# A change to a kernel

A Trainium2 kernel in raw Bass. Each change is traced through the code before it is run; then its result is given, and at the end why.

## The inputs

From the reference program:

~~~python
kernel_name = 'mk_vit_tower_postln_d2_tok_img768_r4_273c7a'
~~~

The reference program's inputs, by name, type and shape:

~~~text
x: float32 [32, 3, 64, 64]
L0_tok_W_proj: float32 [192, 768]
L0_tok_b_proj: float32 [192]
L0_tok_g_in: float32 [768]
L0_tok_g_out: float32 [192]
L0_attn_Wq: float32 [192, 192]
L0_attn_bq: float32 [192]
L0_attn_Wk: float32 [192, 192]
L0_attn_bk: float32 [192]
L0_attn_Wv: float32 [192, 192]
L0_attn_bv: float32 [192]
L0_attn_Aq: float32 [2, 192]
L0_attn_Bq: float32 [192, 2]
L0_attn_Ak: float32 [2, 192]
L0_attn_Bk: float32 [192, 2]
L0_attn_Av: float32 [2, 192]
L0_attn_Bv: float32 [192, 2]
L0_attn_Wo: float32 [192, 192]
L0_attn_bo: float32 [192]
L0_attn_Wg: float32 [8, 16]
L0_attn_bg: float32 [8]
L0_attn_gru_const: float32 [1, 12, 1, 1]
L0_attn_rel_embed: float32 [80, 12]
L0_ffn_ln_gamma: float32 [192]
L0_ffn_ln_beta: float32 [192]
L0_ffn_router_w: float32 [192, 8]
L0_ffn_w1: float32 [8, 192, 768]
L0_ffn_w2: float32 [8, 768, 192]
L1_attn_time_maa_x: float32 [1, 1, 192]
L1_attn_time_maa_w: float32 [1, 1, 192]
L1_attn_time_maa_k: float32 [1, 1, 192]
L1_attn_time_maa_v: float32 [1, 1, 192]
L1_attn_time_maa_r: float32 [1, 1, 192]
L1_attn_time_maa_g: float32 [1, 1, 192]
L1_attn_maa_w1: float32 [192, 160]
L1_attn_maa_w2: float32 [5, 32, 192]
L1_attn_time_decay: float32 [1, 1, 192]
L1_attn_decay_w1: float32 [192, 64]
L1_attn_decay_w2: float32 [64, 192]
L1_attn_lucid_temp: float32 [1, 12, 1, 1]
L1_attn_Wr: float32 [192, 192]
L1_attn_Wk: float32 [192, 192]
L1_attn_Wv: float32 [192, 192]
L1_attn_Wg: float32 [192, 192]
L1_attn_Wo: float32 [192, 192]
L1_attn_ln_w: float32 [192]
L1_attn_ln_b: float32 [192]
L1_ffn_gate_w: float32 [192, 8]
L1_ffn_gate_b: float32 [8]
L1_ffn_w1: float32 [8, 192, 768]
L1_ffn_b1: float32 [8, 768]
L1_ffn_w2: float32 [8, 768, 192]
L1_ffn_b2: float32 [8, 192]
~~~

## The kernel

This version passes the check below. Parts that the changes do not touch are left out, as marked.

~~~python
from contextlib import ExitStack
from itertools import chain
import numpy as np
import concourse.bass as bass
from concourse import mybir
F32 = mybir.dt.float32
I32 = mybir.dt.int32
U32 = mybir.dt.uint32
ALU = mybir.AluOpType
ACT = mybir.ActivationFunctionType
AX = mybir.AxisListType
BATCH, T, D, HEADS, HD = 32, 16, 192, 12, 16
TOK = BATCH * T
TILES, HALVES = TOK // 128, 2
HT = TOK // HALVES
BLK = HT // 32
PATCH_DIM, PCH = 768, 6
NEXP, DFF, FCH = 8, 768, 6
D1 = D - 128
SYS = 96
WCOLS = DFF + DFF // 2 + FCH * D
MIX = 5
MIX_ORDER = (1, 2, 0, 3, 4)
RMS_EPS, LN_EPS, GN_EPS = 1e-5, 1e-5, 64e-5
MASKED = -1e30
ARENA = 6610
# ... lines 27 to 32 left out
CONST, NCONST = _columns(
# ... lines 34 to 36 left out
ROW, NROW = _columns(
    ("b_proj", D), ("g_out", D), ("ln_gamma", D), ("ln_beta", D), ("ln_w", D), ("ln_b", D),
    ("gru", HEADS), ("lucid", HEADS), ("gate_b", NEXP), ("bg", 8))
TOKP, NTOKP = _columns(("w", PCH * D), ("gin", PCH))
# ... lines 41 to 45 left out
def vit_tower_kernel(nc, consts, rows, x_t, tok_pack, att0_pack, lora_pack, att1_pack, w_l0, w_l1,
                     p_dram, s_dram, out):
    ctx = ExitStack()
    with ctx:
        def sb(name, shape, dt=F32):
            return ctx.enter_context(nc.sbuf_tensor(name, shape, dt))
        def sem(name):
            return ctx.enter_context(nc.semaphore(name))
        bank = [ctx.enter_context(nc.psum_tensor(f"bank{i}", [128, 512], F32)) for i in range(8)]
        arena = sb("arena", [128, ARENA])
        used = [0, 0]
        def shared(layer, shape):
            n = int(np.prod(shape[1:]))
            at = used[layer]
            used[layer] += n
            assert used[layer] <= ARENA, (layer, used)
            names = " ".join(f"a{i}" for i in range(len(shape) - 1))
            ap = arena[0:shape[0], at:at + n]
            if len(shape) == 2:
                return ap
            return ap.rearrange(f"p ({names}) -> p {names}", **{f"a{i}": k for i, k in enumerate(shape[1:])})
        scratch = sb("scratch", [128, 3, BLK * HEADS * 32])
# ... lines 68 to 76 left out
        def c(name, p=128):
            a, n = CONST[name]
            return con[0:p, a:a + n]
        def r(name):
            a, n = ROW[name]
            return row[:, a:a + n]
        def col(tile_, table, name, p=128):
            a, n = table[name]
            return tile_[0:p, a:a + n]
# ... lines 86 to 104 left out
        b2 = col(att1, ATT1, "b2", 8)
        h0 = sb("h0", [128, TILES, D])
        h1 = sb("h1", [128, TILES, D])
        h2 = sb("h2", [128, TILES, D])
        h3 = h0
        acc = sb("acc", [128, TILES, D])
        pre = sb("pre", [128, TILES, D])
        xffn = pre
# ... lines 113 to 123 left out
        ss = sb("ss", [128, 2, 4])
# ... lines 125 to 140 left out
        ct0 = sb("ct0", [128, HT])
        ct1 = sb("ct1", [128, HT])
# ... lines 143 to 148 left out
        gts = sb("gts", [128, TILES, NEXP])
        gts_t = sb("gts_t", [8, 2, 128])
        hid = scratch[:, 2, :].rearrange("p (a j n) -> p a j n", a=2, j=FCH)
        ysc = sb("ysc", [128, 2, 2, D])
        dx0 = shared(1, [128, HT])
        dx1 = shared(1, [D1, HT])
        xx0 = shared(1, [128, HT])
        xx1 = shared(1, [D1, HT])
# ... lines 157 to 183 left out
        pmat = pv[:, :, :, 0:T]
        temp = sb("temp", [128, 3, HEADS])
        sysm = sysm_all[0:SYS]
        prod = scratch[0:SYS, 0, 0:2 * T * (T + HD)].rearrange("p (i t k) -> p i t k", i=2, t=T)
        piv = sb("piv", [SYS, 2])
        gsum = sb("gsum", [128, 24])
        gsq = sb("gsq", [128, 2, D])
# ... lines 191 to 203 left out
        S = {n: sem(n) for n in names}
        ld_x = [sem(f"ld_x{ch}") for ch in range(PCH)]
        ld_w = [[sem(f"ld_w{l}_{e}") for e in range(NEXP)] for l in range(2)]
        order = ["tok1", "tok2", "a0_0", "f0_0", "a0_1", "f0_1", "h2_0", "gn_0", "h3_0", "h2_1",
                 "out_0", "gn_1", "h3_1", "out_1"]
        width = {"tok1": 4, "tok2": 4, "gn_0": 24, "gn_1": 24}
        bx, by, bz = bank[5], bank[6], bank[7]
        def place(copy, dst, quadrants, done):
            src = vals[:].rearrange("p i (g j k) -> p i g j k", g=3, j=4)
            for j in quadrants:
                for b in range(4):
                    copy(dst[32 * j:32 * j + 32, b::4, :, j, :], src[32 * b:32 * b + 32, :, :, j, :]).then_inc(done, 1)
        def run(*steps):
            for _ in chain(*steps):
                pass
        def wait_slots(n):
            for _ in range(n):
                yield
        block = ctx.enter_context(nc.Block())
        def units(m):
            return (3 * (m + 1) + 1) // 2
        def bc(ap, axis, n):
            a = ap.unsqueeze(axis)
            shape = list(a.shape)
            shape[axis] = n
            return a.broadcast_to(shape)
        @block.sync
        def _(sp):
            sp.dma_start(tokp[:], tok_pack).then_inc(S["ld_tok"], 16)
            for ch in range(PCH):
                sp.dma_start(xt[:, ch, :], x_t[:, ch * TOK:(ch + 1) * TOK]).then_inc(ld_x[ch], 16)
            for e in range(NEXP):
                sp.dma_start(wexp[:, e, :], w_l0[e]).then_inc(ld_w[0][e], 16)
            for s in range(HALVES):
                for i in range(2):
                    sp.wait_ge(S["v_ready"], s + 1)
                    sp.wait_ge(S["p_mat"], 2 * s + i + 1)
                    sp.dma_start(p_dram[2 * s + i].rearrange("h p k -> p h k"), pv[:, i]).then_inc(S["st_p"], 16)
                sp.wait_ge(S["st_p"], 32 * (s + 1))
                for i in range(2):
                    src = p_dram[2 * s + i].rearrange("h (b t) k -> (h b) t k", t=T)
                    sp.dma_start(sysm[:, i], src).then_inc(S["ld_g"], 16)
                sp.wait_ge(S["solved"], s + 1)
                for i in range(2):
                    dst = s_dram[2 * s + i].rearrange("h (b t) k -> (h b) t k", t=T)
                    sp.dma_start(dst, sysm[:, i, :, T:]).then_inc(S["st_s"], 16)
                sp.wait_ge(S["st_s"], 32 * (s + 1))
                for i in range(2):
                    sp.dma_start(vals[:, i].rearrange("p (h k) -> p h k", h=HEADS),
                                 s_dram[2 * s + i].rearrange("h p k -> p h k")).then_inc(S["ld_s"], 16)
            for s in range(HALVES):
                sp.wait_ge(S["out_ready"], s + 1)
                for i in range(2):
                    t = 2 * s + i
                    sp.dma_start(out[t], pre[:, t, :]).then_inc(S["st_out"], 16)
            sp.wait_ge(S["st_out"], 16 * TILES)
        @block.tensor
        def _(pe):
# ... lines 262 to 294 left out
            def transpose_half(src, s, dst):
                for i in range(2):
                    t = 2 * s + i
                    nc.tensor.transpose(dst[:, i * 128:(i + 1) * 128], src[:, t, 0:128], c("ident"))
                    tail = src[:, t, 128:D]
                    last = nc.tensor.transpose(dst[0:D1, HT + i * 128:HT + (i + 1) * 128], tail, c("ident"))
                return last
# ... lines 302 to 342 left out
                        last = nc.tensor.transpose(bk[:, g * 128:(g + 1) * 128], p[:, g * 128:(g + 1) * 128], c("ident"))
# ... lines 344 to 362 left out
                yield
            def route(l, s):
                n = 2 * l + s
                if l == 0:
                    pe.wait_ge(S["x_ready"], s + 1)
                else:
                    pe.wait_ge(S["h3_ready"], s + 1)
                if n == 0:
                    pe.wait_ge(S["ld_att1"], 16)
                transpose_half(xffn if l == 0 else h3, s, by).then_inc(S["ff_tr"], 1)
                yield
                pe.wait_ge(S["ff_ft"], 3 * (n + 1))
                for i in range(2):
                    o = bz[:, i * NEXP:(i + 1) * NEXP]
                    mm(o, f0[1 + 2 * l][:, s, i * 128:(i + 1) * 128], router[l][:, 0, :], start=True, stop=False)
                    last = mm(o, f1[1 + 2 * l][0:D1, s, i * 128:(i + 1) * 128], router[l][0:D1, 1, :],
                              start=False, stop=True)
                last.then_inc(S["ff_lg"], 1)
                yield
                if l:
                    pe.wait_ge(S["gts_ready"], n + 1)
                    for i in range(2):
                        last = nc.tensor.transpose(bx[0:NEXP, i * 128:(i + 1) * 128], gts[:, 2 * s + i, :], c("ident"))
                    last.then_inc(S["gt_tr"], 1)
                    pe.wait_ge(S["gt_ev"], s + 1)
                    for i in range(2):
                        last = mm(by[:, i * D:(i + 1) * D], gts_t[:, i, :], b2, start=True, stop=True)
                    last.then_inc(S["b2_mm"], 1)
            def up(l, s, e):
                ph = 2 * l + s
                pe.wait_ge(ld_w[l][e], 16)
                fa, fb = f0[1 + 2 * l][:, s, :], f1[1 + 2 * l][:, s, :]
                for jp in range(3):
                    n = (ph * NEXP + e) * 3 + jp
                    if n >= 4 and n % 2 == 0:
                        pe.wait_ge(S["h_act"], 2 * (n // 2 - 1))
                    outs = [bank[2 * (n // 2 % 2) + a][:, (n % 2) * HT:(n % 2 + 1) * HT] for a in range(2)]
                    for a in range(2):
                        j = 2 * jp + a
                        mm(outs[a], wexp[:, e, j * 128:(j + 1) * 128], fa, start=True, stop=False)
                    for a in range(2):
                        o = DFF + jp * 128
                        last = mm(outs[a], wexp[64 * a:64 * a + 64, e, o:o + 128], fb[64 * a:64 * a + 64, :],
                                  start=False, stop=True)
                    if n % 2:
                        last.then_inc(S["h_mm"], 1)
# ... lines 409 to 419 left out
            def experts(l, s, between=()):
                pe.wait_ge(S["acc_init"], 2 * l + s + 1)
                between = iter(between)
                for e in range(NEXP):
                    up(l, s, e)
                    next(between, None)
                    if e:
                        down(l, s, e - 1)
                        next(between, None)
                down(l, s, NEXP - 1)
                for _ in between:
                    pass
# ... lines 432 to 523 left out
                        last = nc.tensor.transpose(bk[:, g * 128:(g + 1) * 128], a[:, g * 128:(g + 1) * 128], c("ident"))
# ... lines 525 to 533 left out
                              start=True, stop=True)
                return last
            def post1(s):
                pe.wait_ge(S["at_ready"], 2 * (s + 1))
                pe.wait_ge(S["x_placed"], 16 * (s + 1))
                for i in range(2):
                    for b in range(4):
                        n = 4 * i + b
                        for g in range(3):
                            last = mm(bz[32 * b:32 * b + 32, i * D + g * 64:i * D + (g + 1) * 64],
                                      atr[:, i, g, 32 * b:32 * b + 32], vx1[:, n, g].rearrange("p h k -> p (h k)"),
                                      start=True, stop=True)
                last.then_inc(S["a1_y"], 1)
                yield
                pe.wait_ge(S["gn_ready"], s + 1)
                transpose_half(gsq, 0, bx).then_inc(S["a1_ytr"], 1)
                yield
                pe.wait_ge(S["yt_ready"], 2 * (s + 1))
                for i in range(2):
                    o = bz[:, i * D:(i + 1) * D]
                    mm(o, ct0[:, i * 128:(i + 1) * 128], wo1[:, 0, :], start=True, stop=False)
                    last = mm(o, ct1[0:D1, i * 128:(i + 1) * 128], wo1[0:D1, 1, :], start=False, stop=True)
                last.then_inc(S["a1_wo"], 1)
                yield
            tokens()
            composites()
            run(attention0(0), route(0, 0))
            experts(0, 0, chain(attention0(1), wait_slots(1), route(0, 1)))
            experts(0, 1, pre1(0))
            run(post1(0), route(1, 0))
            experts(1, 0, pre1(1))
            run(post1(1), route(1, 1))
            experts(1, 1)
        @block.scalar
        def _(act):
            count = [0]
            def link(ins):
                count[0] += 1
                ins.then_inc(S["act_chain"], 1)
                act.wait_ge(S["act_chain"], count[0])
# ... lines 574 to 587 left out
            def copy_ft(n, s, src, ready, got, inc, full=False):
                act.wait_ge(S[ready], got)
                f(f0[n][:, s, :], src[:, 0:HT], ACT.Copy).then_inc(S[inc], 1)
                f(f1[n][0:D1, s, :], src[0:D1, HT:2 * HT], ACT.Copy).then_inc(S[inc], 1)
                if full:
                    f(f1[n][D1:128, s, :], src[0:D1, HT:2 * HT], ACT.Copy).then_inc(S[inc], 1)
            def attention0(s):
                copy_ft(0, s, bx, "a0_tr", s + 1, "a0_ft")
                yield
                act.wait_ge(S["a0_q"], s + 1)
                f(q0, by[:, 0:HT], ACT.Copy).then_inc(S["q_ready"], 1)
                f(q1, by[0:D1, HT:], ACT.Copy).then_inc(S["q_ready"], 1)
                act.wait_ge(S["gate_in"], s + 1)
                f(vals[:].rearrange("p i k -> p (i k)"), bx[:, 0:2 * D], ACT.Copy).then_inc(S["v_out"], 1)
                g = gates0[:].rearrange("p i h a -> p (i h a)")
                f(g, g, ACT.Exp, scale=-1.0).then_inc(S["gate_exp"], 1)
                yield
                act.wait_ge(S["v_out"], s + 1)
                act.wait_ge(S["vx_zero"], 1)
                place(lambda o, x: f(o, x, ACT.Copy), vx, (0, 1), S["v_placed"])
                yield
                for i, bk in enumerate((bx, by)):
                    act.wait_ge(S["s_shift"], 2 * s + i + 1)
                    p = prob[:, i].rearrange("p h k -> p (h k)")
                    f(p, p, ACT.Exp).then_inc(S["s_exp"], 1)
                    if i:
                        act.wait_ge(S["a0_pt"], 2 * s + 1)
                        f(ptr[:, 0].rearrange("p g k -> p (g k)"), bx[:, 0:384], ACT.Copy).then_inc(S["pt_ready"], 1)
                    yield
                act.wait_ge(S["a0_pt"], 2 * s + 2)
                f(ptr[:, 1].rearrange("p g k -> p (g k)"), by[:, 0:384], ACT.Copy).then_inc(S["pt_ready"], 1)
                act.wait_ge(S["a0_ctx"], s + 1)
                f(ct0[:], bz[:, 0:HT], ACT.Copy).then_inc(S["ct_ready"], 1)
                f(ct1[0:D1, :], bz[0:D1, HT:], ACT.Copy).then_inc(S["ct_ready"], 1)
                yield
            def route(l, s):
                n = 2 * l + s
                copy_ft(1 + 2 * l, s, by, "ff_tr", n + 1, "ff_ft", full=True)
                yield
                act.wait_ge(S["top_in"], n + 1)
                f(topd[:, :, 1:2], topd[:, :, 0:1], ACT.Exp).then_inc(S["top_exp"], 1)
                yield
                if l:
                    act.wait_ge(S["gt_tr"], s + 1)
                    f(gts_t[:].rearrange("p i k -> p (i k)"), bx[0:NEXP, 0:256], ACT.Copy).then_inc(S["gt_ev"], 1)
            def up(l, s, u):
                u += (2 * l + s) * 12
                m = (2 * u + 1) // 3
                if m >= 2:
                    act.wait_ge(S["y_mm"], m - 1)
                act.wait_ge(S["h_mm"], u + 1)
                chunks = hid.rearrange("p a j n -> p (a j) n")
                for a in range(2):
                    src = bank[2 * (u % 2) + a]
                    if l == 0:
                        at = 4 * (u % 3) + a
                        f(chunks[:, at:at + 3:2, :], src[:].rearrange("p (j n) -> p j n", j=2), ACT.Silu)\
                            .then_inc(S["h_act"], 1)
                    else:
                        for j in range(2):
                            ch = 4 * u + a + 2 * j
                            ins = f(chunks[:, ch % 12, :], src[:, j * HT:(j + 1) * HT], ACT.Gelu,
                                    bias=b1[:, ch % (NEXP * FCH):ch % (NEXP * FCH) + 1])
                        ins.then_inc(S["h_act"], 1)
# ... lines 652 to 662 left out
            def experts(l, s, between=()):
                act.wait_ge(S["gts_ready"], 2 * l + s + 1)
                between = iter(between)
                done = 0
                for e in range(NEXP):
                    while done < 3 * (e + 1) // 2:
                        up(l, s, done)
                        done += 1
                    next(between, None)
                    if e:
                        down(l, s, e - 1)
                        next(between, None)
                down(l, s, NEXP - 1)
                for _ in between:
                    pass
# ... lines 678 to 731 left out
                f(sg[:].rearrange("p i k -> p (i k)"), sg[:].rearrange("p i k -> p (i k)"), ACT.Silu)\
                    .then_inc(S["g_ready"], 1)
            def post1(s):
                act.wait_ge(S["ld_s"], 32 * (s + 1))
                place(lambda o, x: f(o, x, ACT.Copy), vx1, (0, 1), S["x_placed"])
                act.wait_ge(S["y_in"], s + 1)
                f(gsq[:].rearrange("p i k -> p (i k)"), pre[:, 2 * s:2 * s + 2, :].rearrange("p i k -> p (i k)"),
                  ACT.Square).then_inc(S["y_sq"], 1)
                yield
                act.wait_ge(S["a1_ytr"], s + 1)
                f(ct0[:], bx[:, 0:HT], ACT.Copy).then_inc(S["yt_ready"], 1)
                f(ct1[0:D1, :], bx[0:D1, HT:], ACT.Copy).then_inc(S["yt_ready"], 1)
                yield
                yield
            loads()
            tokens()
            temperature()
            run(attention0(0), route(0, 0))
            experts(0, 0, chain(attention0(1), wait_slots(2), route(0, 1)))
            experts(0, 1, pre1(0))
            run(post1(0), route(1, 0))
            experts(1, 0, pre1(1))
            run(post1(1), route(1, 1))
            experts(1, 1)
        @block.vector
        def _(dve):
            v = nc.vector
            count = [0]
            def link(ins):
                count[0] += 1
                ins.then_inc(S["dve_chain"], 1)
                dve.wait_ge(S["dve_chain"], count[0])
            def flat(ap):
                return ap.rearrange("p a b -> p (a b)")
# ... lines 766 to 769 left out
            def ask(name, src, scale, eps):
                q = order.index(name)
                n = width.get(name, 2)
                v.tensor_scalar(var_in[:, q % 2, 0:n], src, scale, eps, ALU.mult, ALU.add).then_inc(S["var_ready"], 1)
            def layer_norm(name, s, src, dst, ready=None):
                for i in range(2):
                    link(v.bn_stats(stats[:, 2 * s + i, :], src[:, 2 * s + i, :]))
                    link(v.bn_aggr(mv[:, 2 * s + i, :], stats[:, 2 * s + i, :]))
                ask(name, mv[:, 2 * s:2 * s + 2, 1], 1.0, LN_EPS)
                rs = inv_sqrt(name, 2)
                for i in range(2):
                    ins = v.tensor_scalar(dst[:, 2 * s + i, :], src[:, 2 * s + i, :], mv[:, 2 * s + i, 0:1],
                                          rs[:, i:i + 1], ALU.subtract, ALU.mult)
                    if i == 1 and ready:
                        ins.then_inc(S[ready], 1)
                        dve.wait_ge(S[ready], s + 1)
                    else:
                        link(ins)
# ... lines 788 to 838 left out
            def expand(slot, a, d):
                xa, xb = expanded(slot)
                v.tensor_tensor(xa, bc(a, 2, 8), bc(bc(c("head8"), 1, 4), 3, 32), ALU.mult)
                return v.tensor_tensor(xb, bc(d, 2, 4), bc(bc(c("head8", D1)[:, 0:4], 1, 4), 3, 32), ALU.mult)
            def blocks(tile_, i):
                return tile_[:, 128 * i:128 * i + 128].rearrange("p (b k) -> p b k", b=4)
# ... lines 845 to 890 left out
                    .then_inc(S["x_ready"], 1)
            def route(l, s):
                n = 2 * l + s
                dve.wait_ge(S["ff_lg"], n + 1)
                src = bz[:, 0:2 * NEXP].rearrange("p (i k) -> p i k", i=2)
                if l == 0:
                    link(v.tensor_copy(lg[:], src))
                else:
                    link(v.tensor_tensor(lg[:], src, bc(r("gate_b"), 1, 2), ALU.add))
                for i in range(2):
                    link(v.max(top[:, i, :], lg[:, i, :]))
                    link(v.max_index(topi[:, i, :], top[:, i, :], lg[:, i, :]))
                v.tensor_tensor(topd[:, :, 0:1], top[:, :, 1:2], top[:, :, 0:1], ALU.subtract).then_inc(S["top_in"], 1)
                link(v.tensor_copy(topf[:], topi[:, :, 0:2]))
                dve.wait_ge(S["top_exp"], n + 1)
                link(v.tensor_scalar(topd[:, :, 2:3], topd[:, :, 1:2], 1.0, None, ALU.add))
                link(v.reciprocal(topd[:, :, 2:3], topd[:, :, 2:3]))
                link(v.tensor_tensor(topd[:, :, 1:2], topd[:, :, 1:2], topd[:, :, 2:3], ALU.mult))
                for k in range(2):
                    link(v.tensor_tensor(hot[:, k], bc(c("iota8"), 1, 2), topf[:, :, k:k + 1].broadcast_to([128, 2, NEXP]),
                                         ALU.is_equal))
                    link(v.tensor_tensor(hot[:, k], hot[:, k],
                                         topd[:, :, 2 - k:3 - k].broadcast_to([128, 2, NEXP]), ALU.mult))
                a = slice(2 * s, 2 * s + 2)
                v.tensor_tensor(gts[:, a, :], hot[:, 0], hot[:, 1], ALU.add).then_inc(S["gts_ready"], 1)
                if l == 0:
                    v.tensor_scalar(acc[:, a, :], h1[:, a, :], 2.0, None, ALU.mult).then_inc(S["acc_init"], 1)
                else:
                    dve.wait_ge(S["b2_mm"], s + 1)
                    v.tensor_tensor(acc[:, a, :], by[:, 0:2 * D].rearrange("p (i k) -> p i k", i=2), h3[:, a, :],
                                    ALU.add).then_inc(S["acc_init"], 1)
            def pre1(s):
                fa, fb = f0[2][:, s, :], f1[2][0:D1, s, :]
                dve.wait_ge(S["ld_att1"], 16)
                dve.wait_ge(S["a1_ft"], 4 * (s + 1))
                v.scalar_tensor_tensor(xx0[:], dx0[:], maa[:, 0, 0:1], fa, ALU.mult, ALU.add)
                v.scalar_tensor_tensor(xx1[:], dx1[:], maa[0:D1, 1, 0:1], fb, ALU.mult, ALU.add)\
                    .then_inc(S["a1_xx"], 1)
                for n, m in enumerate(MIX_ORDER):
                    dve.wait_ge(S["a1_mm"], MIX * s + n + 1)
                    bk = (bx, by, bz)[n % 3]
                    v.scalar_tensor_tensor(xc0[:, m, :], bk[:, 0:HT], maa[:, 0, 1 + m:2 + m], dx0, ALU.add, ALU.mult)
                    v.scalar_tensor_tensor(xc1[:, m, :], bk[0:D1, HT:], maa[0:D1, 1, 1 + m:2 + m], dx1,
                                           ALU.add, ALU.mult).then_inc(S["a1_xd"], 1)
                dve.wait_ge(S["n2_ready"], s + 1)
                for kn, kt in ((kn0, kt0), (kn1, kt1)):
                    link(v.tensor_scalar(kn, kn, 1e-12, None, ALU.max))
                    link(v.reciprocal(kn, kn))
                    link(v.tensor_tensor(kn, kn, kt, ALU.mult))
                for i in range(2):
                    expand(i, blocks(kn0, i), blocks(kn1, i)).then_inc(S["kn_ready"], 1)
                for i, bk in enumerate((bz, bx)):
                    dve.wait_ge(S["a1_gram"], 2 * s + i + 1)
                    link(v.tensor_tensor(gram[s][i], bk[:, 0:384].rearrange("p (h k) -> p h k", h=HEADS),
                                         bc(temp[:, 0, :], 2, 32), ALU.mult))
                    v.tensor_scalar(gram[s][i], gram[s][i], -20.0, 20.0, ALU.max, ALU.min).then_inc(S["gram_in"], 1)
                for i in range(2):
                    dve.wait_ge(S["gram_exp"], 2 * s + i + 1)
                    link(v.tensor_scalar(pmat[:, i], gram[s][i][:, :, 0:T], c("even"), None, ALU.mult))
                    link(v.scalar_tensor_tensor(pmat[:, i], gram[s][i][:, :, T:], c("odd"), pmat[:, i],
                                                ALU.mult, ALU.add))
                    v.tensor_tensor(pmat[:, i], pmat[:, i], bc(c("eye16"), 1, HEADS), ALU.add)\
                        .then_inc(S["p_mat"], 1)
                dve.wait_ge(S["a1_g"], s + 1)
                v.tensor_copy(flat(sg), bx[:, 0:2 * D]).then_inc(S["g_raw"], 1)
                dve.wait_ge(S["a1_cs"], s + 1)
                v.tensor_scalar(cs0.rearrange("p i d k -> p (i d k)"), by[:], -60.0, 60.0, ALU.max, ALU.min)
                v.tensor_scalar(cs1.rearrange("p i d k -> p (i d k)"), bz[0:D1, :], -60.0, 60.0,
                                ALU.max, ALU.min).then_inc(S["cs_ready"], 1)
                dve.wait_ge(S["ex_ready"], s + 1)
                dve.wait_ge(S["rk_ready"], s + 1)
                for ex, rt, kt in ((ex0, rt0, kt0), (ex1, rt1, kt1)):
                    for kind in range(4):
                        op = rt if kind < 2 else kt
                        link(v.tensor_tensor(ex[:, kind], ex[:, kind], op.rearrange("p (i k) -> p i k", i=2), ALU.mult))
                for i in range(2):
                    for m in range(2):
                        ins = expand((2 + 2 * i + m) % 4, ex0[:, 2 + m, i].rearrange("p (b k) -> p b k", b=4),
                                     ex1[:, 2 + m, i].rearrange("p (b k) -> p b k", b=4))
                    ins.then_inc(S["dk_ready"], 1)
                for i, banks in enumerate(((bx, by), (bz, bx))):
                    dve.wait_ge(S["a1_ab"], 2 * s + i + 1)
                    for mask, bk in zip(("lower", "upper"), banks):
                        ins = v.copy_predicated(amix[:, i], bc(c(mask), 1, HEADS).bitcast(I32),
                                                bk[:, 0:384].rearrange("p (h k) -> p h k", h=HEADS))
                        if mask == "lower":
                            link(ins)
                    ins.then_inc(S["a_mix"], 1)
            def solve(s):
                dve.wait_ge(S["ld_g"], 32 * (s + 1))
                W = T + HD
                for k in range(T):
                    link(v.reciprocal(piv[:], sysm[:, :, k, k]))
                    link(v.tensor_tensor(sysm[:, :, k, k + 1:W], sysm[:, :, k, k + 1:W], bc(piv[:], 2, W - k - 1),
                                         ALU.mult))
                    if k == T - 1:
                        break
                    pr = prod[:, :, k + 1:T, k + 1:W]
                    link(v.tensor_tensor(pr, bc(sysm[:, :, k + 1:T, k], 3, W - k - 1),
                                         bc(sysm[:, :, k, k + 1:W], 2, T - k - 1), ALU.mult))
                    link(v.tensor_tensor(sysm[:, :, k + 1:T, k + 1:W], sysm[:, :, k + 1:T, k + 1:W], pr, ALU.subtract))
                for k in range(T - 1, 0, -1):
                    pr = prod[:, :, 0:k, T:W]
                    link(v.tensor_tensor(pr, bc(sysm[:, :, 0:k, k], 3, HD), bc(sysm[:, :, k, T:W], 2, k), ALU.mult))
                    ins = v.tensor_tensor(sysm[:, :, 0:k, T:W], sysm[:, :, 0:k, T:W], pr, ALU.subtract)
                    if k > 1:
                        link(ins)
                ins.then_inc(S["solved"], 1)
            def experts_done(name, n, s, dst, ready):
                dve.wait_ge(S["acc_add"], NEXP * (n + 1))
                layer_norm(name, s, acc, dst, ready)
            def post1(s):
                a = slice(2 * s, 2 * s + 2)
                dve.wait_ge(S["ld_s"], 32 * (s + 1))
                place(v.tensor_copy, vx1, (2, 3), S["x_placed"])
                dve.wait_ge(S["a1_y"], s + 1)
                y = bz[:, 0:2 * D].rearrange("p (n k) -> p n k", k=HD)
                yc = pre[:, a, :].rearrange("p i (h k) -> p (i h) k", k=HD)
                link(v.tensor_reduce(gsum[:], y, AX.X, ALU.add))
                link(v.tensor_scalar(gsum[:], gsum[:], 1.0 / HD, None, ALU.mult))
                v.tensor_tensor(yc, y, bc(gsum[:], 2, HD), ALU.subtract).then_inc(S["y_in"], 1)
                dve.wait_ge(S["y_sq"], s + 1)
                link(v.tensor_reduce(gsum[:], gsq[:].rearrange("p i (h k) -> p (i h) k", k=HD), AX.X, ALU.add))
                ask(f"gn_{s}", gsum[:], 1.0 / HD, GN_EPS)
                rs = inv_sqrt(f"gn_{s}", 24)
                link(v.tensor_tensor(yc, yc, bc(rs, 2, HD), ALU.mult))
                link(v.tensor_tensor(pre[:, a, :], pre[:, a, :], bc(r("ln_w"), 1, 2), ALU.mult))
                link(v.tensor_tensor(pre[:, a, :], pre[:, a, :], bc(r("ln_b"), 1, 2), ALU.add))
                dve.wait_ge(S["g_ready"], s + 1)
                v.tensor_tensor(gsq[:], pre[:, a, :], sg[:], ALU.mult).then_inc(S["gn_ready"], 1)
                dve.wait_ge(S["a1_wo"], s + 1)
                v.tensor_tensor(pre[:, a, :], bz[:, 0:2 * D].rearrange("p (i k) -> p i k", i=2), h2[:, a, :],
                                ALU.add).then_inc(S["wo1_read"], 1)
                dve.wait_ge(S["wo1_read"], s + 1)
                layer_norm(f"h3_{s}", s, pre, h3, "h3_ready")
            v.memset(f1[0][D1:D1 + 1, :, :], 1.0).then_inc(S["ones_set"], 1)
            v.memset(ct1[D1:D1 + 1, :], 1.0).then_inc(S["ones_set"], 1)
            tokens()
            composites()
            attention0(0)
            route(0, 0)
            attention0(1)
            route(0, 1)
            experts_done("h2_0", 0, 0, h2, "h2_ready")
            dve.wait_ge(S["amix_zero"], 1)
            v.memset(t1[64:65, :], 1.0).then_inc(S["t1_ones"], 1)
            pre1(0)
            solve(0)
            post1(0)
            route(1, 0)
            experts_done("h2_1", 1, 1, h2, "h2_ready")
            pre1(1)
            solve(1)
            experts_done("out_0", 2, 0, pre, "out_ready")
            post1(1)
            route(1, 1)
            experts_done("out_1", 3, 1, pre, "out_ready")
        @block.gpsimd
        def _(pool):
            g = nc.gpsimd
            def power(name):
                q, n = order.index(name), width.get(name, 2)
                pool.wait_ge(S["var_ready"], q + 1)
                g.tensor_tensor(rstd[:, q % 2, 0:n], var_in[:, q % 2, 0:n], c("neghalf").broadcast_to([128, n]),
                                ALU.pow).then_inc(S["rstd_ready"], 1)
            def add_experts(l, s, first=0, end=NEXP):
                a = slice(2 * s, 2 * s + 2)
                for e in range(first, end):
                    m = (2 * l + s) * NEXP + e
                    pool.wait_ge(S["y_act"], m + 1)
                    if e == 0:
                        pool.wait_ge(S["acc_init"], 2 * l + s + 1)
                    else:
                        pool.wait_ge(S["acc_add"], m)
                    g.tensor_tensor(acc[:, a, :], acc[:, a, :], ysc[:, m % 2], ALU.add).then_inc(S["acc_add"], 1)
            def mixes(s):
                for n, m in enumerate(MIX_ORDER):
                    pool.wait_ge(S["a1_xd"], MIX * s + n + 1)
                    g.tensor_tensor(xc0[:, m, :], xc0[:, m, :], f0[2][:, s, :], ALU.add)
                    g.tensor_tensor(xc1[:, m, :], xc1[:, m, :], f1[2][0:D1, s, :], ALU.add).then_inc(S["xc_ready"], 1)
            g.memset(amix[:], 0.0).then_inc(S["amix_zero"], 1)
            g.memset(vx1[:], 0.0).then_inc(S["vx_zero"], 1)
            pool.wait_ge(S["ld_const"], 16)
            power("tok1")
            power("tok2")
            power("a0_0")
            power("f0_0")
            add_experts(0, 0, end=3)
            power("a0_1")
            power("f0_1")
            add_experts(0, 0, first=3)
            power("h2_0")
            add_experts(0, 1, end=1)
            mixes(0)
            add_experts(0, 1, first=1)
            power("gn_0")
            power("h3_0")
            power("h2_1")
            add_experts(1, 0, end=1)
            mixes(1)
            add_experts(1, 0, first=1)
            power("out_0")
            power("gn_1")
            power("h3_1")
            add_experts(1, 1)
            power("out_1")
def _constants():
    p = np.arange(128)
# ... lines 1099 to 1111 left out
    parts = {
# ... lines 1113 to 1116 left out
        "anti16": anti, "iota8": np.tile(np.arange(8), (128, 1)), "one": np.ones((128, 1)),
# ... lines 1118 to 1137 left out
def kernel(**inputs):
# ... lines 1139 to 1155 left out
    att0 = _pack(ATT0, {
# ... lines 1157 to 1159 left out
        "wg": _chunks(np.tile(a0["Wg"].T, (HEADS, 1))),
# ... lines 1161 to 1179 left out
    args = [nc.dram_tensor(n, a.shape, F32, kind="ExternalInput").ap() for n, a in arrays.items()]
    scratch = [nc.dram_tensor("p_scratch", (TILES, HEADS, 128, T + HD), F32, kind="Internal").ap(),
               nc.dram_tensor("s_scratch", (TILES, HEADS, 128, HD), F32, kind="Internal").ap()]
    out = nc.dram_tensor("out", (TILES, 128, D), F32, kind="ExternalOutput").ap()
# ... lines 1184 to 1187 left out
~~~

## The check

Each version is built for the chip and then run in the instruction-level simulator with its race detector on. The run must end, and the outputs must be finite and agree with the reference within bounds. A version can fail by a data race, a semaphore race, a deadlock, NaN or inf, wrong values, a read of memory that it has not written, or a refusal by the build. The simulator fills memory that was never written with NaN and refuses most reads of bytes that still belong to an earlier tile. The race detector takes semaphore waits and drains, with what follows from them, as order. Queue order serves between TensorE's matmuls and transposes, except in the row-tile case below; on another engine it does not order a compute instruction's write after an earlier compute instruction's read, whatever the distance. It also counts as data races, when nothing orders them, two engines on one PSUM bank and 32-partition quadrant, reads included; two matmuls from different row tiles of one tiling mode into one bank and quadrant; and two Pool instructions in which different Q7 cores both read or both write the same 16 partitions, the cores being counted from each operand's start partition. A wait on an engine's compute instruction covers its earlier compute instructions. Most reads of SBUF or PSUM bytes last written under another tensor's name are refused, padding included.

## Change 1, to the kernel above

~~~diff
--- before.py
+++ after.py
@@ -1,5 +1,5 @@
 from contextlib import ExitStack
-from itertools import chain
+from itertools import chain, islice
 import numpy as np
 import concourse.bass as bass
 from concourse import mybir
@@ -150,6 +150,7 @@
         gts_t = sb("gts_t", [8, 2, 128])
         hid = scratch[:, 2, :].rearrange("p (a j n) -> p a j n", a=2, j=FCH)
         ysc = sb("ysc", [128, 2, 2, D])
+        PROD_AT = used[1]
         dx0 = shared(1, [128, HT])
         dx1 = shared(1, [D1, HT])
         xx0 = shared(1, [128, HT])
@@ -184,7 +185,7 @@
         pmat = pv[:, :, :, 0:T]
         temp = sb("temp", [128, 3, HEADS])
         sysm = sysm_all[0:SYS]
-        prod = scratch[0:SYS, 0, 0:2 * T * (T + HD)].rearrange("p (i t k) -> p i t k", i=2, t=T)
+        prod = arena[0:SYS, PROD_AT:PROD_AT + 2 * T * (T + HD)].rearrange("p (i t k) -> p i t k", i=2, t=T)
         piv = sb("piv", [SYS, 2])
         gsum = sb("gsum", [128, 24])
         gsq = sb("gsq", [128, 2, D])
@@ -204,8 +205,8 @@
         S = {n: sem(n) for n in names}
         ld_x = [sem(f"ld_x{ch}") for ch in range(PCH)]
         ld_w = [[sem(f"ld_w{l}_{e}") for e in range(NEXP)] for l in range(2)]
-        order = ["tok1", "tok2", "a0_0", "f0_0", "a0_1", "f0_1", "h2_0", "gn_0", "h3_0", "h2_1",
-                 "out_0", "gn_1", "h3_1", "out_1"]
+        order = ["tok1", "tok2", "a0_0", "f0_0", "a0_1", "f0_1", "h2_0", "h2_1", "gn_0", "h3_0",
+                 "gn_1", "h3_1", "out_0", "out_1"]
         width = {"tok1": 4, "tok2": 4, "gn_0": 24, "gn_1": 24}
         bx, by, bz = bank[5], bank[6], bank[7]
         def place(copy, dst, quadrants, done):
@@ -213,9 +214,17 @@
             for j in quadrants:
                 for b in range(4):
                     copy(dst[32 * j:32 * j + 32, b::4, :, j, :], src[32 * b:32 * b + 32, :, :, j, :]).then_inc(done, 1)
+        def after_banks(s):
+            return (bx, by, bz) if s else (bank[0], bank[1], bank[2])
         def run(*steps):
             for _ in chain(*steps):
                 pass
+        def weave(order, **steps):
+            for name in order:
+                next(steps[name], None)
+            for rest in steps.values():
+                for _ in rest:
+                    pass
         def wait_slots(n):
             for _ in range(n):
                 yield
@@ -363,17 +372,18 @@
                 yield
             def route(l, s):
                 n = 2 * l + s
+                pa, pb, pc = after_banks(1 if l == 0 else s)
                 if l == 0:
                     pe.wait_ge(S["x_ready"], s + 1)
                 else:
                     pe.wait_ge(S["h3_ready"], s + 1)
                 if n == 0:
                     pe.wait_ge(S["ld_att1"], 16)
-                transpose_half(xffn if l == 0 else h3, s, by).then_inc(S["ff_tr"], 1)
+                transpose_half(xffn if l == 0 else h3, s, pb).then_inc(S["ff_tr"], 1)
                 yield
                 pe.wait_ge(S["ff_ft"], 3 * (n + 1))
                 for i in range(2):
-                    o = bz[:, i * NEXP:(i + 1) * NEXP]
+                    o = pc[:, i * NEXP:(i + 1) * NEXP]
                     mm(o, f0[1 + 2 * l][:, s, i * 128:(i + 1) * 128], router[l][:, 0, :], start=True, stop=False)
                     last = mm(o, f1[1 + 2 * l][0:D1, s, i * 128:(i + 1) * 128], router[l][0:D1, 1, :],
                               start=False, stop=True)
@@ -382,11 +392,11 @@
                 if l:
                     pe.wait_ge(S["gts_ready"], n + 1)
                     for i in range(2):
-                        last = nc.tensor.transpose(bx[0:NEXP, i * 128:(i + 1) * 128], gts[:, 2 * s + i, :], c("ident"))
+                        last = nc.tensor.transpose(pa[0:NEXP, i * 128:(i + 1) * 128], gts[:, 2 * s + i, :], c("ident"))
                     last.then_inc(S["gt_tr"], 1)
                     pe.wait_ge(S["gt_ev"], s + 1)
                     for i in range(2):
-                        last = mm(by[:, i * D:(i + 1) * D], gts_t[:, i, :], b2, start=True, stop=True)
+                        last = mm(pb[:, i * D:(i + 1) * D], gts_t[:, i, :], b2, start=True, stop=True)
                     last.then_inc(S["b2_mm"], 1)
             def up(l, s, e):
                 ph = 2 * l + s
@@ -534,23 +544,24 @@
                               start=True, stop=True)
                 return last
             def post1(s):
+                pa, pb, pc = after_banks(s)
                 pe.wait_ge(S["at_ready"], 2 * (s + 1))
                 pe.wait_ge(S["x_placed"], 16 * (s + 1))
                 for i in range(2):
                     for b in range(4):
                         n = 4 * i + b
                         for g in range(3):
-                            last = mm(bz[32 * b:32 * b + 32, i * D + g * 64:i * D + (g + 1) * 64],
+                            last = mm(pc[32 * b:32 * b + 32, i * D + g * 64:i * D + (g + 1) * 64],
                                       atr[:, i, g, 32 * b:32 * b + 32], vx1[:, n, g].rearrange("p h k -> p (h k)"),
                                       start=True, stop=True)
                 last.then_inc(S["a1_y"], 1)
                 yield
                 pe.wait_ge(S["gn_ready"], s + 1)
-                transpose_half(gsq, 0, bx).then_inc(S["a1_ytr"], 1)
+                transpose_half(gsq, 0, pa).then_inc(S["a1_ytr"], 1)
                 yield
                 pe.wait_ge(S["yt_ready"], 2 * (s + 1))
                 for i in range(2):
-                    o = bz[:, i * D:(i + 1) * D]
+                    o = pc[:, i * D:(i + 1) * D]
                     mm(o, ct0[:, i * 128:(i + 1) * 128], wo1[:, 0, :], start=True, stop=False)
                     last = mm(o, ct1[0:D1, i * 128:(i + 1) * 128], wo1[0:D1, 1, :], start=False, stop=True)
                 last.then_inc(S["a1_wo"], 1)
@@ -560,9 +571,9 @@
             run(attention0(0), route(0, 0))
             experts(0, 0, chain(attention0(1), wait_slots(1), route(0, 1)))
             experts(0, 1, pre1(0))
-            run(post1(0), route(1, 0))
-            experts(1, 0, pre1(1))
-            run(post1(1), route(1, 1))
+            second = pre1(1)
+            weave("apapapapapap", a=chain(post1(0), route(1, 0)), p=islice(second, 6))
+            experts(1, 0, chain(second, post1(1), route(1, 1)))
             experts(1, 1)
         @block.scalar
         def _(act):
@@ -622,14 +633,15 @@
                 yield
             def route(l, s):
                 n = 2 * l + s
-                copy_ft(1 + 2 * l, s, by, "ff_tr", n + 1, "ff_ft", full=True)
+                pa, pb, pc = after_banks(1 if l == 0 else s)
+                copy_ft(1 + 2 * l, s, pb, "ff_tr", n + 1, "ff_ft", full=True)
                 yield
                 act.wait_ge(S["top_in"], n + 1)
                 f(topd[:, :, 1:2], topd[:, :, 0:1], ACT.Exp).then_inc(S["top_exp"], 1)
                 yield
                 if l:
                     act.wait_ge(S["gt_tr"], s + 1)
-                    f(gts_t[:].rearrange("p i k -> p (i k)"), bx[0:NEXP, 0:256], ACT.Copy).then_inc(S["gt_ev"], 1)
+                    f(gts_t[:].rearrange("p i k -> p (i k)"), pa[0:NEXP, 0:256], ACT.Copy).then_inc(S["gt_ev"], 1)
             def up(l, s, u):
                 u += (2 * l + s) * 12
                 m = (2 * u + 1) // 3
@@ -732,6 +744,7 @@
                 f(sg[:].rearrange("p i k -> p (i k)"), sg[:].rearrange("p i k -> p (i k)"), ACT.Silu)\
                     .then_inc(S["g_ready"], 1)
             def post1(s):
+                pa, pb, pc = after_banks(s)
                 act.wait_ge(S["ld_s"], 32 * (s + 1))
                 place(lambda o, x: f(o, x, ACT.Copy), vx1, (0, 1), S["x_placed"])
                 act.wait_ge(S["y_in"], s + 1)
@@ -739,8 +752,8 @@
                   ACT.Square).then_inc(S["y_sq"], 1)
                 yield
                 act.wait_ge(S["a1_ytr"], s + 1)
-                f(ct0[:], bx[:, 0:HT], ACT.Copy).then_inc(S["yt_ready"], 1)
-                f(ct1[0:D1, :], bx[0:D1, HT:], ACT.Copy).then_inc(S["yt_ready"], 1)
+                f(ct0[:], pa[:, 0:HT], ACT.Copy).then_inc(S["yt_ready"], 1)
+                f(ct1[0:D1, :], pa[0:D1, HT:], ACT.Copy).then_inc(S["yt_ready"], 1)
                 yield
                 yield
             loads()
@@ -749,9 +762,9 @@
             run(attention0(0), route(0, 0))
             experts(0, 0, chain(attention0(1), wait_slots(2), route(0, 1)))
             experts(0, 1, pre1(0))
-            run(post1(0), route(1, 0))
-            experts(1, 0, pre1(1))
-            run(post1(1), route(1, 1))
+            second = pre1(1)
+            weave("apapapapapap", a=chain(post1(0), route(1, 0)), p=islice(second, 6))
+            experts(1, 0, chain(second, post1(1), route(1, 1)))
             experts(1, 1)
         @block.vector
         def _(dve):
@@ -891,8 +904,9 @@
                     .then_inc(S["x_ready"], 1)
             def route(l, s):
                 n = 2 * l + s
+                pa, pb, pc = after_banks(1 if l == 0 else s)
                 dve.wait_ge(S["ff_lg"], n + 1)
-                src = bz[:, 0:2 * NEXP].rearrange("p (i k) -> p i k", i=2)
+                src = pc[:, 0:2 * NEXP].rearrange("p (i k) -> p i k", i=2)
                 if l == 0:
                     link(v.tensor_copy(lg[:], src))
                 else:
@@ -901,6 +915,7 @@
                     link(v.max(top[:, i, :], lg[:, i, :]))
                     link(v.max_index(topi[:, i, :], top[:, i, :], lg[:, i, :]))
                 v.tensor_tensor(topd[:, :, 0:1], top[:, :, 1:2], top[:, :, 0:1], ALU.subtract).then_inc(S["top_in"], 1)
+                yield
                 link(v.tensor_copy(topf[:], topi[:, :, 0:2]))
                 dve.wait_ge(S["top_exp"], n + 1)
                 link(v.tensor_scalar(topd[:, :, 2:3], topd[:, :, 1:2], 1.0, None, ALU.add))
@@ -916,8 +931,9 @@
                 if l == 0:
                     v.tensor_scalar(acc[:, a, :], h1[:, a, :], 2.0, None, ALU.mult).then_inc(S["acc_init"], 1)
                 else:
+                    yield
                     dve.wait_ge(S["b2_mm"], s + 1)
-                    v.tensor_tensor(acc[:, a, :], by[:, 0:2 * D].rearrange("p (i k) -> p i k", i=2), h3[:, a, :],
+                    v.tensor_tensor(acc[:, a, :], pb[:, 0:2 * D].rearrange("p (i k) -> p i k", i=2), h3[:, a, :],
                                     ALU.add).then_inc(S["acc_init"], 1)
             def pre1(s):
                 fa, fb = f0[2][:, s, :], f1[2][0:D1, s, :]
@@ -926,12 +942,15 @@
                 v.scalar_tensor_tensor(xx0[:], dx0[:], maa[:, 0, 0:1], fa, ALU.mult, ALU.add)
                 v.scalar_tensor_tensor(xx1[:], dx1[:], maa[0:D1, 1, 0:1], fb, ALU.mult, ALU.add)\
                     .then_inc(S["a1_xx"], 1)
+                yield
                 for n, m in enumerate(MIX_ORDER):
                     dve.wait_ge(S["a1_mm"], MIX * s + n + 1)
                     bk = (bx, by, bz)[n % 3]
                     v.scalar_tensor_tensor(xc0[:, m, :], bk[:, 0:HT], maa[:, 0, 1 + m:2 + m], dx0, ALU.add, ALU.mult)
                     v.scalar_tensor_tensor(xc1[:, m, :], bk[0:D1, HT:], maa[0:D1, 1, 1 + m:2 + m], dx1,
                                            ALU.add, ALU.mult).then_inc(S["a1_xd"], 1)
+                    if n in (1, 4):
+                        yield
                 dve.wait_ge(S["n2_ready"], s + 1)
                 for kn, kt in ((kn0, kt0), (kn1, kt1)):
                     link(v.tensor_scalar(kn, kn, 1e-12, None, ALU.max))
@@ -939,11 +958,13 @@
                     link(v.tensor_tensor(kn, kn, kt, ALU.mult))
                 for i in range(2):
                     expand(i, blocks(kn0, i), blocks(kn1, i)).then_inc(S["kn_ready"], 1)
+                yield
                 for i, bk in enumerate((bz, bx)):
                     dve.wait_ge(S["a1_gram"], 2 * s + i + 1)
                     link(v.tensor_tensor(gram[s][i], bk[:, 0:384].rearrange("p (h k) -> p h k", h=HEADS),
                                          bc(temp[:, 0, :], 2, 32), ALU.mult))
                     v.tensor_scalar(gram[s][i], gram[s][i], -20.0, 20.0, ALU.max, ALU.min).then_inc(S["gram_in"], 1)
+                yield
                 for i in range(2):
                     dve.wait_ge(S["gram_exp"], 2 * s + i + 1)
                     link(v.tensor_scalar(pmat[:, i], gram[s][i][:, :, 0:T], c("even"), None, ALU.mult))
@@ -951,12 +972,15 @@
                                                 ALU.mult, ALU.add))
                     v.tensor_tensor(pmat[:, i], pmat[:, i], bc(c("eye16"), 1, HEADS), ALU.add)\
                         .then_inc(S["p_mat"], 1)
+                yield
                 dve.wait_ge(S["a1_g"], s + 1)
                 v.tensor_copy(flat(sg), bx[:, 0:2 * D]).then_inc(S["g_raw"], 1)
+                yield
                 dve.wait_ge(S["a1_cs"], s + 1)
                 v.tensor_scalar(cs0.rearrange("p i d k -> p (i d k)"), by[:], -60.0, 60.0, ALU.max, ALU.min)
                 v.tensor_scalar(cs1.rearrange("p i d k -> p (i d k)"), bz[0:D1, :], -60.0, 60.0,
                                 ALU.max, ALU.min).then_inc(S["cs_ready"], 1)
+                yield
                 dve.wait_ge(S["ex_ready"], s + 1)
                 dve.wait_ge(S["rk_ready"], s + 1)
                 for ex, rt, kt in ((ex0, rt0, kt0), (ex1, rt1, kt1)):
@@ -968,6 +992,7 @@
                         ins = expand((2 + 2 * i + m) % 4, ex0[:, 2 + m, i].rearrange("p (b k) -> p b k", b=4),
                                      ex1[:, 2 + m, i].rearrange("p (b k) -> p b k", b=4))
                     ins.then_inc(S["dk_ready"], 1)
+                    yield
                 for i, banks in enumerate(((bx, by), (bz, bx))):
                     dve.wait_ge(S["a1_ab"], 2 * s + i + 1)
                     for mask, bk in zip(("lower", "upper"), banks):
@@ -976,6 +1001,7 @@
                         if mask == "lower":
                             link(ins)
                     ins.then_inc(S["a_mix"], 1)
+                    yield
             def solve(s):
                 dve.wait_ge(S["ld_g"], 32 * (s + 1))
                 W = T + HD
@@ -989,26 +1015,30 @@
                     link(v.tensor_tensor(pr, bc(sysm[:, :, k + 1:T, k], 3, W - k - 1),
                                          bc(sysm[:, :, k, k + 1:W], 2, T - k - 1), ALU.mult))
                     link(v.tensor_tensor(sysm[:, :, k + 1:T, k + 1:W], sysm[:, :, k + 1:T, k + 1:W], pr, ALU.subtract))
+                    yield
                 for k in range(T - 1, 0, -1):
                     pr = prod[:, :, 0:k, T:W]
                     link(v.tensor_tensor(pr, bc(sysm[:, :, 0:k, k], 3, HD), bc(sysm[:, :, k, T:W], 2, k), ALU.mult))
                     ins = v.tensor_tensor(sysm[:, :, 0:k, T:W], sysm[:, :, 0:k, T:W], pr, ALU.subtract)
                     if k > 1:
                         link(ins)
+                        yield
                 ins.then_inc(S["solved"], 1)
             def experts_done(name, n, s, dst, ready):
                 dve.wait_ge(S["acc_add"], NEXP * (n + 1))
                 layer_norm(name, s, acc, dst, ready)
             def post1(s):
                 a = slice(2 * s, 2 * s + 2)
+                pa, pb, pc = after_banks(s)
                 dve.wait_ge(S["ld_s"], 32 * (s + 1))
                 place(v.tensor_copy, vx1, (2, 3), S["x_placed"])
                 dve.wait_ge(S["a1_y"], s + 1)
-                y = bz[:, 0:2 * D].rearrange("p (n k) -> p n k", k=HD)
+                y = pc[:, 0:2 * D].rearrange("p (n k) -> p n k", k=HD)
                 yc = pre[:, a, :].rearrange("p i (h k) -> p (i h) k", k=HD)
                 link(v.tensor_reduce(gsum[:], y, AX.X, ALU.add))
                 link(v.tensor_scalar(gsum[:], gsum[:], 1.0 / HD, None, ALU.mult))
                 v.tensor_tensor(yc, y, bc(gsum[:], 2, HD), ALU.subtract).then_inc(S["y_in"], 1)
+                yield
                 dve.wait_ge(S["y_sq"], s + 1)
                 link(v.tensor_reduce(gsum[:], gsq[:].rearrange("p i (h k) -> p (i h) k", k=HD), AX.X, ALU.add))
                 ask(f"gn_{s}", gsum[:], 1.0 / HD, GN_EPS)
@@ -1018,8 +1048,9 @@
                 link(v.tensor_tensor(pre[:, a, :], pre[:, a, :], bc(r("ln_b"), 1, 2), ALU.add))
                 dve.wait_ge(S["g_ready"], s + 1)
                 v.tensor_tensor(gsq[:], pre[:, a, :], sg[:], ALU.mult).then_inc(S["gn_ready"], 1)
+                yield
                 dve.wait_ge(S["a1_wo"], s + 1)
-                v.tensor_tensor(pre[:, a, :], bz[:, 0:2 * D].rearrange("p (i k) -> p i k", i=2), h2[:, a, :],
+                v.tensor_tensor(pre[:, a, :], pc[:, 0:2 * D].rearrange("p (i k) -> p i k", i=2), h2[:, a, :],
                                 ALU.add).then_inc(S["wo1_read"], 1)
                 dve.wait_ge(S["wo1_read"], s + 1)
                 layer_norm(f"h3_{s}", s, pre, h3, "h3_ready")
@@ -1028,22 +1059,19 @@
             tokens()
             composites()
             attention0(0)
-            route(0, 0)
+            run(route(0, 0))
             attention0(1)
-            route(0, 1)
+            run(route(0, 1))
             experts_done("h2_0", 0, 0, h2, "h2_ready")
             dve.wait_ge(S["amix_zero"], 1)
             v.memset(t1[64:65, :], 1.0).then_inc(S["t1_ones"], 1)
-            pre1(0)
-            solve(0)
-            post1(0)
-            route(1, 0)
+            weave("pppppp" + "ssss" + "p" + "ss" + "p" + "ss" + "pp" + "sss" + "p" + "sss" + "p", p=pre1(0), s=solve(0))
             experts_done("h2_1", 1, 1, h2, "h2_ready")
-            pre1(1)
-            solve(1)
+            second, solution = pre1(1), solve(1)
+            weave("apapapaaa", a=chain(post1(0), route(1, 0)), p=islice(second, 6))
+            weave("ssss" + "p" + "ss" + "p" + "ss" + "pp" + "sss" + "p" + "sss" + "p", p=second, s=solution)
+            run(post1(1), route(1, 1))
             experts_done("out_0", 2, 0, pre, "out_ready")
-            post1(1)
-            route(1, 1)
             experts_done("out_1", 3, 1, pre, "out_ready")
         @block.gpsimd
         def _(pool):
@@ -1063,8 +1091,8 @@
                     else:
                         pool.wait_ge(S["acc_add"], m)
                     g.tensor_tensor(acc[:, a, :], acc[:, a, :], ysc[:, m % 2], ALU.add).then_inc(S["acc_add"], 1)
-            def mixes(s):
-                for n, m in enumerate(MIX_ORDER):
+            def mixes(s, first=0, end=MIX):
+                for n, m in list(enumerate(MIX_ORDER))[first:end]:
                     pool.wait_ge(S["a1_xd"], MIX * s + n + 1)
                     g.tensor_tensor(xc0[:, m, :], xc0[:, m, :], f0[2][:, s, :], ALU.add)
                     g.tensor_tensor(xc1[:, m, :], xc1[:, m, :], f1[2][0:D1, s, :], ALU.add).then_inc(S["xc_ready"], 1)
@@ -1083,15 +1111,16 @@
             add_experts(0, 1, end=1)
             mixes(0)
             add_experts(0, 1, first=1)
+            power("h2_1")
             power("gn_0")
+            mixes(1, end=3)
             power("h3_0")
-            power("h2_1")
-            add_experts(1, 0, end=1)
-            mixes(1)
-            add_experts(1, 0, first=1)
-            power("out_0")
+            mixes(1, first=3)
+            add_experts(1, 0, end=6)
             power("gn_1")
             power("h3_1")
+            add_experts(1, 0, first=6)
+            power("out_0")
             add_experts(1, 1)
             power("out_1")
 def _constants():
~~~

### Trace

1. The diff, in order.
   - Import: adds `islice`.
   - `PROD_AT` and `prod`: the solve's product moves from `scratch` slot 0 to the arena bytes from `PROD_AT`, under `dx0`, `dx1`, `xx0`, `xx1`.
   - `order`: h2_1 now precedes gn_0, and gn_1 and h3_1 precede out_0.
   - `after_banks`, `weave`: banks 0, 1, 2 for half 0 and 5, 6, 7 for half 1; a step interleaver.
   - PE, ACT and DVE `route` and `post1`: bank operands become `pa`, `pb`, `pc`.
   - PE and ACT drivers: post1(0) and route(1,0) woven with six steps of pre1(1); the rest goes into experts(1,0).
   - DVE: yields added to route, pre1, solve and post1; new weaves; out_0 comes after route(1,1).
   - Pool: `mixes(s, first, end)`; new sequence of `power`, `mixes`, `add_experts`.

2. Size of `prod`. 2*T*(T+HD) = 2*16*32 = 1024 floats. The four arena tensors hold 4*256 = 1024 floats, so `prod` covers exactly those columns on partitions 0 to 95. Every product is written before the subtract reads it, under the same tensor name `arena`. No bounds or unwritten read appears.

3. Does solve(0) overwrite `dx0` or `xx0` while still needed? The DVE weave begins "pppppp", which runs pre1(0) up to the `p_mat` yield. The last printed reads under the name `dx` are the n=4 `scalar_tensor_tensor`, which increments `a1_xd`. Pool's mixes(0) waits for it. Before solving, DVE waits `ld_g`, which SP's loads increment after `st_p` and `p_mat`. The PE and ACT bodies of pre1 are left out, so the exact final PE read of `xx` is not printed. The mix results are waited for by `a1_mm`, and no fault is shown.

4. Does pre1(1) write `dx` while solve(0) uses `prod`? ACT's first woven step is post1(0), which begins `act.wait_ge(S["ld_s"], 32 * (s + 1))`. SP issues those loads after `solved` and `st_s`. ACT's pre1(1) steps are later in its stream. DVE's `xx` writes also follow its own `ld_s` wait, so the printed accesses are ordered.

5. Banks in post1(0). PE writes `pc` = bank 2 after `x_placed` reaches 16. Eight of those increments are ACT's, issued after its experts(0,1) reads of banks 2 and 3. Waiting on ACT's later instructions covers the reads. Banks 0 and 1 follow through `gn_ready` and `h3_ready`. At the other end, experts(1,0) waits `acc_init` 3, which DVE gives after its bank 1 read. This overlap closes.

6. `rstd` order before the woven part. DVE asks h2_0 (q=6), then h2_1 (q=7), then gn_0 (q=8), then h3_0 (q=9). Pool runs `power("h2_0")`, half 1's experts, `power("h2_1")`, `power("gn_0")`, then h3_0 further down. Names and indices agree.

7. The DVE weave is `weave("apapapaaa", a=chain(post1(0), route(1, 0)), p=islice(second, 6))`.
   - a1: post1(0) up to `y_in`.
   - p1: pre1(1) up to `a1_xx`.
   - a2: gn_0 through `gn_ready`.
   - p2: mix loop n=0, n=1, stopped by `if n in (1, 4): yield`.
   - a3: post1's tail, with `layer_norm(f"h3_{s}", s, pre, h3, "h3_ready")`, then route up to `top_in`.
   - p3: mix loop n=2, 3, 4.
   The n=2 mix is thus issued only after the h3_0 layer norm.

8. Pool beside it is `power("gn_0")`, `mixes(1, end=3)`, `power("h3_0")`, `mixes(1, first=3)`. The slice `[first:end]` gives n=0, 1, 2 for the first call. The wait is `pool.wait_ge(S["a1_xd"], MIX * s + n + 1)`: values 6, 7, 8. Half 0 leaves `a1_xd` at 5. DVE's p2 brings it to 7. The third trip needs 8.

9. Can anything else raise `a1_xd` to 8? The increment is on DVE's `xc1` instruction, once per n, and the next is in p3. Could DVE reach p3 while Pool waits? In a3, after `wo1_read`, `layer_norm` calls `ask("h3_0", ...)` and then `rs = inv_sqrt(name, 2)`. The body of `inv_sqrt` is left out. Its result is the `rstd` value produced by Pool's `power(name)`, which alone does the `ALU.pow` and increments `rstd_ready`. The subtract-multiply consumes `rs` immediately, so DVE must receive `rstd_ready` = 10 for q=9. Pool issues `power("h3_0")` only after passing `a1_xd` >= 8.

10. Could the dependency be escaped downstream, even if the wait for `rstd` were elsewhere? Still in a3, DVE runs route's `dve.wait_ge(S["ff_lg"], n + 1)` with n=2. PE produces it after `h3_ready`, which DVE gives on the normalised output. That needs the same reciprocal root. Pool is in program order on its queue and cannot take `power("h3_0")` ahead of the blocked mix. The circle is DVE h3_0 -> Pool power h3_0 -> Pool mix n=2 -> DVE p3 -> DVE h3_0.

11. Is the state before the circle reachable? gn_0 is served before the mixes, and mixes n=0 and n=1 find 6 and 7. PE's a3 gives `a1_wo` from its own post1 step, after p1 and p2 of its unseen pre1. Should PE stall earlier there, the run would also stop. Either way no schedule passes.

12. Remaining places. In half 0, `mixes(0)` runs whole, and DVE's "pppppp" has no layer norm between its mixes, so it is free. In half 1's tail, Pool's `add_experts(1, 0, end=6)`, gn_1, h3_1 follow `acc_init` of route(1,0), and DVE runs post1(1) before out_0, in the new `order`. `power("out_0")` comes after the last two expert adds, as DVE's `acc_add` wait requires. `islice(second, 6)` stops without taking a seventh step, so `second` resumes at `g_raw`.

13. Weighing. The arena alias and the bank moves show no unordered access in the printed lines. The count of 8 against 7 is certain on every schedule: Pool waits for the third mix and DVE waits for h3_0. The forecast is a stop with both engines blocked.

Verdict before the run: it deadlocks (chance of passing: 3 in 100).

### Result

The version deadlocked.

~~~text
DeadlockException: Deadlock detected!
simulate(): machine quiescent with 61 timeline(s) still parked — deadlock:
  core 0 I-1015: parked on SemWait { wait: SyncWait { sync_type: semaphore, id: 209, ant_name: Some("h3_ready"), wait_mode: sem_ge_imm, wait_value: Some(1), wait_reg: None }, receive_overhead_ns: 29 }
  core 0 I-1988: parked on SemWait { wait: SyncWait { sync_type: semaphore, id: 144, ant_name: Some("ff_tr"), wait_mode: sem_ge_imm, wait_value: Some(3), wait_reg: None }, receive_overhead_ns: 8 }
[cut]
~~~

## Trying a fix

Step 9 found it: Pool's `mixes(1, end=3)` wants `a1_xd` at 8 while DVE stands at 7, so h3_0 gets no root. I-1015's `h3_ready` 1 and I-1988's `ff_tr` 3 wait downstream. The split must match DVE's `n in (1, 4)`, which the Pool slice alone can supply.

~~~diff
--- before.py
+++ after.py
@@ -1114,7 +1114,7 @@
             power("h2_1")
             power("gn_0")
-            mixes(1, end=3)
+            mixes(1, end=2)
             power("h3_0")
-            mixes(1, first=3)
+            mixes(1, first=2)
             add_experts(1, 0, end=6)
             power("gn_1")
~~~

Pool now waits only for 6 and 7 before `power("h3_0")`, both given by DVE before that layer norm, and takes 8, 9 and 10 afterwards. All five mixes still run once and in order. The remaining risk is a second stop around `gn_1`, which Pool serves after six expert adds, or a race in the unprinted steps of PE and ACT. Neither shows in the printed lines, so a pass is likely. Chance of passing: 77 in 100.

The patched version deadlocked.

~~~text
DeadlockException: Deadlock detected!
simulate(): machine quiescent with 18 timeline(s) still parked — deadlock:
  Core 0: PE waits for DVE, DVE waits for PL, PL waits for ACT, ACT waits for PE.
  Core 0: PE is stuck at I-1311 (Matmult, kernel.py:307): gn_ready (Sem205) is 1 and must be >= 2. DVE I-3278 (TensorTensor, kernel.py:1050) would add 1, but comes 4 instructions after I-3271, where DVE is stuck.
  Core 0: DVE 
~~~

### A second try, on top of the first

The first fault is gone and a second one, hidden by it, shows. PE stands in post1(1) at the transpose of `gsq`, where `gn_ready` is 1 and must be 2. DVE I-3271, four instructions before I-3278, needs the root of gn_1. Pool serves that root only after `add_experts(1, 0, end=6)`, which waits for six `y_act` of this phase. ACT then waits for PE, whose later `down` calls come behind the blocked slot. With k steps of `second` left, the blocked slot is k + 2, and `down(e - 1)` precedes slot 2e + 1. If k is about 5 to 10 (the body is left out), only three to five experts are finished there. A repair in Pool's stream alone must serve gn_1 after fewer adds, yet keep enough adds that ACT can refill `ysc`, likely two experts behind.

~~~diff
--- before.py
+++ after.py
@@ -1117,8 +1117,9 @@
             power("h3_0")
             mixes(1, first=2)
-            add_experts(1, 0, end=6)
+            add_experts(1, 0, end=3)
             power("gn_1")
+            add_experts(1, 0, first=3, end=4)
             power("h3_1")
-            add_experts(1, 0, first=6)
+            add_experts(1, 0, first=4)
             power("out_0")
             add_experts(1, 1)
~~~

Pool reaches gn_1 after three adds and h3_1 after four; the eight adds and the order of the roots stay as they were. The counts fit if the blocked slot lies between 7 and 12. Outside that range PE or ACT could stop again, either for a root or for a free half of `ysc`. A race in the woven steps, hidden so far by the stops, is the other risk. Chance of passing: 66 in 100.

The patched version passed the check.

The runs bear out two circular waits, and the two patches together cure both: no wait is loosened, and all adds and mixes remain (not run on a chip). Adds 3 to 7 now follow gn_1, so some early adds are given up. The add between gn_1 and h3_1 was not tested alone. The first try's "must match" and "alone" are too strict: for this circle it is enough that Pool asks for no more mixes before h3_0 than DVE has issued by then. Whether fewer would do, or DVE's `n in (1, 4)` could move instead, depends on left-out PE lines. The slot range guessed at left-out lines.

## Why change 1 failed

The deciding rule is from the code: each engine's stream is in order and the waits are explicit. Both circles arise from it in the same way, with Pool's answer to DVE queued behind work that comes only after that answer. Before the change `mixes(1)` followed `power("h3_0")` whole, and PE and ACT ran `post1(1)` after all of `experts(1, 0)`, so gn_1 could follow all eight adds. Once `post1(1)` moved between the experts, the root had to follow no more adds than the experts finished before PE's `gn_ready` wait. It also needs enough adds first for ACT to refill `ysc`, likely with two experts in flight.

The Trainium skill has the queues of ScalarE, VectorE and GpSimdE as strict FIFO, in "PSUM — Partial Sum Buffer", and lists unsatisfiable waits as a hang cause, in "Debugging Trainium Hangs", so a chip would hang too (not run).

The trace in hindsight. Steps 8 and 9 decided the first stop, and both recount correctly. Step 9 rested on the left-out body of `inv_sqrt`, backed by step 10's path through `ff_lg` and `h3_ready`. Steps 3, 4 and 11 touched unprinted PE or ACT `pre1` code. Step 12 fell short: it listed `add_experts(1, 0, end=6)` before gn_1 and tested it against `acc_init` and DVE's order, but not against the slots of `experts(1, 0)` in which PE and ACT now run `post1(1)`. The run after the first try stopped there, and the patched version passed with three adds before gn_1.

To carry over. When one engine's work is cut into interleaved steps, compare each cut on the producer (here n = 0, 1 before the layer norm) with the split counts in the consumer's in-order stream, and check that no wait before a reply needs an increment that the asker, or an engine waiting for the asker, issues only after that reply. Make the check again at each later reply, since the first stop hides the next.
